# A change to a kernel

A Trainium2 kernel in raw Bass. Each change is traced through the code before it is run; then its result is given, and at the end why.

## The inputs

The reference program's inputs, by name, type and shape:

~~~text
x: float32 [8, 112, 512]
ctx_1024: float32 [8, 375, 256]
L0_attn_wq: float32 [512, 512]
L0_attn_wk: float32 [512, 512]
L0_attn_wv: float32 [512, 512]
L0_attn_wo: float32 [512, 512]
L0_xattn_Wq: float32 [512, 2048]
L0_xattn_Wk: float32 [256, 2048]
L0_xattn_Wv: float32 [256, 2048]
L0_xattn_Wo: float32 [2048, 512]
L0_xattn_gq: float32 [128]
L0_xattn_gk: float32 [128]
L0_ffn_gate_w: float32 [8, 512]
L0_ffn_gate_bias: float32 [8]
L0_ffn_shared_gw: float32 [1408, 512]
L0_ffn_shared_dw: float32 [512, 704]
L0_ffn_up_w: float32 [8, 704, 512]
L0_ffn_down_w: float32 [8, 512, 352]
~~~

## The kernel

This version passes the check below. Parts that the changes do not touch are left out, as marked.

~~~python
from contextlib import ExitStack
import concourse.bass as bass
from concourse import mybir
F32 = mybir.dt.float32
F32R = mybir.dt.float32r
U32 = mybir.dt.uint32
ALU = mybir.AluOpType
ACT = mybir.ActivationFunctionType
AX_X = mybir.AxisListType.X
P = 128
BANK = 512
B, T, D = 8, 112, 512
TOK = B * T
DC = D // P
HALF = B // 2
HT = HALF * T
# ... lines 17 to 19 left out
SA_HEADS, SA_DH, WINDOW = 16, 32, 64
# ... lines 21 to 23 left out
XA_HEADS, XA_DH = 16, 128
KV, CD = 375, 256
CC = CD // P
KT_N = 3
KT = KV // KT_N
KVP = KV + 1
PAIRS = XA_HEADS // 2
PW = 2 * XA_DH
# ... lines 32 to 45 stand in the diff
    eng.wait_ge(sem, i * per + n)
def run_slots(eng, slot, head, lag, groups):
# ... lines 48 to 55 left out
def round_high(pool, hi, raw, zero):
    zeros = zero[0:raw.shape[0], 0:1]
    if len(raw.shape) == 3:
        zeros = zeros.unsqueeze(2)
    return pool.tensor_tensor(hi, raw, zeros.broadcast_to(list(raw.shape)), ALU.add)
def three_products(pe, out, st_hi, st_lo, mv_hi, mv_lo, first, last):
    pe.matmul(out, st_hi, mv_hi, start=first, stop=False)
    pe.matmul(out, st_lo, mv_hi, start=False, stop=False)
    return pe.matmul(out, st_hi, mv_lo, start=False, stop=last)
def layer_norm_stages(env, sem, x, rows, tiles, groups=1):
    st, mv, rstd, half = env["ln_stats"], env["ln_mv"], env["ln_rstd"], env["neg_half"]
    ends = [tiles * (g + 1) // groups for g in range(groups)]
    def stat(dve, t):
        dve.bn_stats(st[0:rows, t, :], x[0:rows, t, :]).then_inc(sem["ln_stat"], 1)
        dve.wait_ge(sem["ln_stat"], t + 1)
        dve.bn_aggr(mv[0:rows, t, :], st[0:rows, t, :]).then_inc(sem["ln_mean"], 1)
    def power(pool, g):
# ... lines 73 to 75 left out
        pool.tensor_scalar(part, mv[0:rows, start:end, 1], LN_EPS, None, ALU.add).then_inc(sem["ln_eps"], 1)
        pool.wait_ge(sem["ln_eps"], g + 1)
        pool.tensor_tensor(part, part, half[0:rows, start:end], ALU.pow).then_inc(sem["ln_pow"], 1)
# ... lines 79 to 83 left out
def turn_stages(nc, env, sem, norm_done, banks):
    resid, hi, lo, ident = env["resid"], env["xT_hi"], env["xT_lo"], env["ident"]
    n = len(banks)
    views = [bank[:, 0:DC * P].rearrange("p (c t) -> p c t", c=DC) for bank in banks]
# ... lines 88 to 94 left out
    def high(act, t):
        act.wait_ge(sem["turned"], t + 1)
        act.copy(hi[:, :, t * P:(t + 1) * P], views[t % n]).then_inc(sem["turn_hi"], 1)
    def low(dve, t):
# ... lines 99 to 109 left out
def land_views(nc):
    def views(user, wanted):
        with ExitStack() as es:
            return {n: es.enter_context(nc.sbuf_tensor(f"{user}_{n}", [P] + shape, dt))[:] for n, shape, dt in wanted}
    v = views("land_xa", [("ctx", [B, 2 * CC, KV], F32R), ("wk_raw", [CC, PW], F32),
                          ("wk_hi", [CC, PW], F32R), ("wk_lo", [CC, PW], F32R), ("wq_raw", [DC, PW], F32),
                          ("wq_hi", [DC, PW], F32R), ("wq_lo", [DC, PW], F32R)])
# ... lines 117 to 124 stand in the diff
    wanted = [("qT_hi", [2, TOK], F32R), ("qT_lo", [2, TOK], F32R), ("q_sq", [2, HT], F32), ("k_sq", [KT_N * PW], F32),
              ("k_hat", [KT_N * PW], F32), ("kT_place", [2 * 2 * KVP], F32), ("nat_raw", [2, KT_N * CD], F32)]
    with ExitStack() as es:
        v = {n: es.enter_context(nc.sbuf_tensor("front_" + n, [P] + shape, dt))[:] for n, shape, dt in wanted}
        for n, shape in (("front_banks", [2, BANK]), ("k01_ps", [BANK])):
            v[n] = es.enter_context(nc.psum_tensor("front_" + n, [P] + shape, F32))[:]
        return v
def expert_views(nc):
    F, E, NB = F32, EXPERTS, SLOT_TILES
    pad = 2 * 2 * TOK + 2 * HT + 2 * 2 * KVP + 2 * KT_N * PW - 2 * HC * TOK - 4 * HT
    front = [("h_hi", [HC, TOK], F32R), ("h_lo", [HC, TOK], F32R), ("silu_g", [2, HT], F), ("h_full", [2, HT], F), ("pad", [pad], F),
# ... lines 136 to 138 left out
    blocks = [("x_nat", [2, D], F), ("xb_hi", [D], F32R), ("xb_lo", [D], F32R),
              ("h_blk", [HPAD], F), ("hT", [2 * P], F), ("h3_hi", [P], F32R), ("h3_lo", [P], F32R), ("logitsT", [TOK], F), ("score", [TILES, E], F), ("chosen", [TILES, E], F),
# ... lines 141 to 143 left out
              ("ends", [E], F), ("starts", [E], F), ("passed", [NB, E], F), ("owner_f", [NB], F), ("owner", [NB], U32),
              ("slots_f", [2 * TILES], F), ("slots", [2 * TILES], U32)]
# ... lines 146 to 152 stand in the diff
                v.setdefault(n, es.enter_context(nc.psum_tensor(f"ex_{raw}_{n}", [P] + shape, F32))[:])
    v["logitsT"] = v["logitsT"][0:2 * E]
    v["gate_hi"], v["gate_lo"] = v["gate_hl"][:, :, 0], v["gate_hl"][:, :, 1]
    return v
def self_attention(nc, env, xT, x, ctxT, wvT, w_quads, w_pairs, ctx_nat, gains):
# ... lines 158 to 162 left out
    with ExitStack() as es:
        def sb(name, shape, dt=F32):
# ... lines 165 to 192 left out
        st, mv, rstd, half = env["ln_stats"], env["ln_mv"], env["ln_rstd"], env["neg_half"]
# ... lines 194 to 203 left out
        PROJ_SLOTS = {0: (4, 7), 1: (7, 10), 2: (10, 15), 3: (15, 16)}
# ... lines 205 to 215 left out
        def copies_in(s):
            first, last = PROJ_SLOTS.get(s - 1, (0, 0))
            late = [last - 1] if last > first else []
            first, last = PROJ_SLOTS.get(s, (0, 0))
# ... lines 220 to 222 left out
        def places(buf, q, b):
# ... lines 224 to 226 left out
            at = b % HALF
# ... lines 228 to 231 left out
        def tile_cols(t):
            at = t * P - (HALF * T if t >= HALF else 0)
# ... lines 234 to 246 left out
        def ctx_part(k):
            half, b = divmod(k, HALF)
            return ctx_raw[:, :, b * KV:(b + 1) * KV], half
        @block.sync
        def _(sp):
# ... lines 252 to 282 left out
        def _(pool):
# ... lines 284 to 339 left out
            for k in (6, 7):
                part, _ = ctx_part(k)
# ... lines 342 to 345 left out
        def _(act):
# ... lines 347 to 450 left out
        def _(dve):
# ... lines 452 to 497 left out
            def context_low(k):
                part, _ = ctx_part(k)
# ... lines 500 to 567 left out
        def _(pe):
# ... lines 569 to 614 left out
            def scores(u):
# ... lines 616 to 619 left out
                for r in range(QUAD):
                    rows = slice(r * SA_DH, (r + 1) * SA_DH)
# ... lines 622 to 663 left out
                               wo_part(qk_lo, q), q == 0, q == QUADS - 1).then_inc(sem["y_ready"], 1)
# ... lines 665 to 676 left out
                pe.matmul(tile_bank(b - 1)[:], oT_lo[:, q, cols], wo_part(qk_hi, q), start=False, stop=False).then_inc(sem["y_ready"], 1)
# ... lines 678 to 749 left out
            for t in range(2):
                cols = slice(t * KT, (t + 1) * KT)
                for c in range(CC):
                    mm = three_products(pe, env["k01_ps"][0:KT, t * PW:(t + 1) * PW], ctx[:, 1, c, cols], ctx[:, 1, CC + c, cols],
# ... lines 754 to 764 stand in the diff
    ctx = env["ctx"]
    norm, ahead = env["cross_norm"], env["ex_first"]
    ln_stat, ln_power, ln_apply = layer_norm_stages(env, norm, resid, P, TILES, groups=TILES)
    with ExitStack() as es:
        def sb(name, shape, dt=F32):
            return es.enter_context(nc.sbuf_tensor("xa_" + name, shape, dt))
        def ps(name, shape):
            return es.enter_context(nc.psum_tensor("xa_" + name, shape, F32))
        v = expert_views(nc)
# ... lines 774 to 783 stand in the diff
        top_w, total, mix, over, run = v["top_w"], v["total"], v["mix"], v["over"], v["run"]
        n_tiles, ends, starts, passed = v["n_tiles"], v["ends"], v["starts"], v["passed"]
        owner_f, owner, slots_f, slots = v["owner_f"], v["owner"], v["slots_f"], v["slots"]
        gu_ps, et_ps, ey_ps = v["gu_ps"], v["et_ps"], v["ey_ps"]
        h3_hi, h3_lo = v["h3_hi"], v["h3_lo"]
        THIRD = slice(UNIT_W - D, UNIT_W)
        rest = HID - 2 * P
        first_down_ps = [ey_ps[:, 0], ey_ps[:, 1], gu_ps[:, 0, 0], gu_ps[:, 0, 1], gu_ps[:, 1, 0], gu_ps[:, 1, 1], ey_ps[:, 0]]
        sb("front", [P, FRONT])
# ... lines 793 to 820 left out
        names = """wv_loaded wo_loaded pads_set wv_hi_done wv_lo_done wo_hi_done wo_lo_done
# ... lines 822 to 824 left out
            y_ready y_added nat_raw_1_loaded nat_hi_done nat_lo_done nat_0_stored nat_1_stored nat_0_loaded nat_1_loaded""".split()
        sem = {n: es.enter_context(nc.semaphore("xa_" + n)) for n in names}
        sem.update(env["xa_first"])
        names_x = """gate_loaded consts_set more_consts gate_hi_done gate_lo_done logitsT_ready logitsT_copied logits_ready logits_added
            logits_exp router places_ready owner_ready slots_ready cleared xb_turned xb_hi_done xb_lo_done
            up_ready silu_done mul_done h_hi_done h_lo_done h_turned
            hT_done h3_hi_done h3_lo_done third_hi_done third_lo_done y_ready y_taken y_stored combined stored""".split()
        names_x += [f"{part}_{k}_loaded" for part in ("up", "down") for k in range(1, RING)]
        names_x += [f"x_{k}_loaded" for k in range(2)] + [f"y_{k}_stored" for k in range(2)]
        names_x += [f"scattered_{t}" for t in range(TILES)]
        names_x += [f"got_{k}" for k in range(2 * TILES)]
        xs = {n: es.enter_context(nc.semaphore("ex_" + n)) for n in names_x + LN_SEMS}
        xs.update(env["ex_first"])
# ... lines 838 to 843 stand in the diff
            return 0 if u == 0 else TILES + u - 1
        SPARE = (LAST_U - 2) % RING
        def got_at(n):
            return got[:, n, :] if n < 6 else raw[SPARE][:, (n - 6) * D:(n - 5) * D]
# ... lines 848 to 851 left out
        def split_hi(pool, i, q, name, raw, hi, done, per, count):
            hold(pool, sem[name + "_loaded"], i, 16, 16 * (q + 1))
            hold(pool, sem[done], i, per, count)
            round_high(pool, hi[:], raw[:], env["zero"]).then_inc(sem[name + "_hi_done"], 1)
        def split_lo(dve, i, q, name, raw, hi, lo):
            hold(dve, sem[name + "_hi_done"], i, 1, q + 1)
            dve.tensor_tensor(lo[:], raw[:], hi[:].bitcast(F32), ALU.subtract).then_inc(sem[name + "_lo_done"], 1)
# ... lines 859 to 879 left out
        def joined_cols(j):
            at = j % HALF * 2 * T
# ... lines 882 to 893 left out
        def first_low(eng, c, done):
            eng.wait_ge(sem["k_ready"], 2 * (N - 2 + c // 2))
            eng.wait_ge(xs["up_hi_done"], c + 1)
# ... lines 897 to 899 left out
        def _(sp):
            loads = ((wk_raw, "wk", slice(4 * PW, 6 * PW)), (wv_raw, "wv", slice(6 * PW, 8 * PW)),
                     (wq_raw, "wq", slice(0, 4 * PW)), (wo_raw, "wo", slice(8 * PW, 12 * PW)))
            def load_raw(u):
                if u >= 2:
                    sp.wait_ge(sem["nat_lo_done"], u - 1)
                sp.dma_start(nat_raw[0:KT, u % 2], ctx_nat[u // 2, :, u % 2, :]).then_inc(sem[f"nat_raw_{u % 2}_loaded"], 16)
            def store_nat(u):
                sp.wait_ge(sem["nat_lo_done"], u + 1)
                sp.dma_start(ctx_split[u // 2, :, :, u % 2, :], nat[0:KT, u % 2].bitcast(F32)).then_inc(sem[f"nat_{u % 2}_stored"], 16)
            def load_nat(b, i, u):
                hold(sp, sem["c_ready"], i, B, u - 1)
                sp.dma_start(nat[0:KT, b % 2].bitcast(F32), ctx_split[b // 2, :, :, b % 2, :]).then_inc(sem[f"nat_{b % 2}_loaded"], 16)
            def load_weights(q, name):
                raw, cols = {name: (raw, cols) for raw, name, cols in loads}[name]
                if not isinstance(q, int) or q > 0:
                    sp.wait_ge(sem[name + "_lo_done"], q)
                sp.dma_start(raw[:, :, :].rearrange("p a n -> p (a n)"), w_pairs[q, :, cols]).then_inc(sem[name + "_loaded"], 16)
            def clear(g):
                sp.dma_start(sorted_x.rearrange("(g j p) n -> g p j n", g=CLEARS, p=P)[g],
                             y_sb[:, 0, :].unsqueeze(1).broadcast_to([P, NB // CLEARS, D])).then_inc(xs["cleared"], 16)
# ... lines 921 to 923 left out
            sp.sem_clear(range(ended[0], ended[-1] + 1))
# ... lines 925 to 936 left out
            sp.dma_start(gate_w, gateT).then_inc(xs["gate_loaded"], 16)
            sp.dma_start(gate_b, gate_bias.partition_broadcast(P)).then_inc(xs["gate_loaded"], 16)
# ... lines 939 to 954 left out
            sp.dma_start(raw[0][:, UP], w_units[UNIT_A, :, UP]).then_inc(xs["up_0_loaded"], 16)
            load_nat(2, 0, N - B + 2)
            sp.wait_ge(sem["k_ready"], 2 * (N - B + 3))
            sp.dma_start(raw[0][:, DOWN], w_units[UNIT_A, :, DOWN]).then_inc(xs["down_0_loaded"], 16)
            for u in range(N - B + 3, N):
                load_nat(u % B, 0, u)
            def load_up(u, unit):
                if u == RING:
                    sp.wait_ge(xs["up_lo_v"], 2)
# ... lines 964 to 980 stand in the diff
                    sp.wait_ge(xs["xb_turned"], j - 1)
                sp.dma_start(x_nat[:, j % 2, :], sorted_x[j * P:(j + 1) * P, :]).then_inc(xs[f"x_{j % 2}_loaded"], 16)
            def store_y(j):
                sp.wait_ge(xs["y_taken"], TILES + j + 1)
                sp.dma_start(sorted_y[j * P:(j + 1) * P, :], y_sb[:, j % 2, :]).then_inc(xs[f"y_{j % 2}_stored"], 16)
            for u in (1, 2):
                unit = unit_of(u)
                load_up(u, unit)
                load_down(u, unit)
# ... lines 990 to 1006 left out
            for t in range(TILES):
                sp.wait_ge(xs["ln_done"], t + 1)
                sp.dma_start(flat[t * P:(t + 1) * P, :], resid[:, t, :]).then_inc(xs["stored"], 16)
            sp.wait_ge(xs["stored"], 16 * TILES)
        @block.gpsimd
        def _(pool):
# ... lines 1013 to 1092 left out
                    query_scale(i, m)
            query_scale(0, 0, HALF)
# ... lines 1095 to 1103 stand in the diff
                ln_apply(pool, t)
            ln_apply(pool, 0)
# ... lines 1106 to 1113 left out
            pool.memset(h_blk[:, HID:HPAD], 0.0).then_inc(xs["consts_set"], 1)
# ... lines 1115 to 1117 left out
            for t in range(TILES):
                for k in range(2):
                    at = k * TILES + t
# ... lines 1121 to 1126 left out
            for n in range(GATHERS):
                t, k = divmod(n, 2)
                at = k * TILES + t
                pool.indirect_dma_start(got_at(n), None, sorted_y,
                                        bass.IndirectOffsetOnAxis(ap=slots[:, at:at + 1], axis=0)).then_inc(xs[f"got_{n}"], 16)
# ... lines 1132 to 1134 left out
        def _(act):
            def queries_out(i, p):
# ... lines 1137 to 1140 left out
                act.activation(q_sq[:, h, :], y_ps[:, 0:HT], ACT.Square).then_inc(sem["q_sq_done"], 1)
            def context_high(u):
# ... lines 1143 to 1145 left out
                act.copy(cT_hi[:, :, :, u % 2 * T:(u % 2 + 1) * T], c_view).then_inc(sem["cT_hi_done"], CC)
            def slot(s, i):
                u = s - 3
                if 0 <= u < N:
# ... lines 1150 to 1153 left out
                    for c in range(CC if u in PAIRED else 0):
                        hold(act, sem["c_ready" if c else "c0_ready"], i, B, u + 1)
                        act.copy(cT_hi[:, c, :, u % 2 * T:(u % 2 + 1) * T], c_pair[c][:, 0]).then_inc(sem["cT_hi_done"], 1)
                        if has_pair(u, c):
                            hold(act, sem["cT_lo_done"], i, B, u)
                            act.copy(c_second[:, c], c_pair[c][:, 1]).then_inc(sem["c_second_done"], 1)
# ... lines 1160 to 1165 left out
                if 0 <= u < N:
                    hold(act, sem["kT_ready"], i, B, u + 1)
                    act.copy(kT_hi[:, :, 0:KV], turn_ps[:, :, 0:KV]).then_inc(sem["kT_hi_done"], 1)
# ... lines 1169 to 1173 left out
                if 0 <= u < B:
                    act.wait_ge(sem[f"nat_raw_{u % 2}_loaded"], 16 * (u // 2 + 1))
# ... lines 1176 to 1178 left out
                    act.copy(nat[0:KT, u % 2, 0], nat_raw[0:KT, u % 2]).then_inc(sem["nat_hi_done"], 1)
                u = s - 2
                if 0 <= u < N:
                    hold(act, sem["probsT_ready"], i, B, u + 1)
                    hold(act, sem["c_ready"], i, B, u)
                    act.copy(probsT_hi[0:KT], turn_ps[0:KT, :, 0:KT_N * T]).then_inc(sem["probsT_hi_done"], 1)
# ... lines 1185 to 1194 left out
                if j is not None:
                    hold(act, sem["o_ready"], i, HALF, j + 1)
                    hold(act, sem["y_ready"], i, TILES, TILES * (j // HALF - 1) + min(2 * (j % HALF) + 2, TILES))
                    act.copy(oT_hi[:, :, joined_cols(j)], o_view).then_inc(sem["oT_hi_done"], 1)
# ... lines 1199 to 1201 left out
                if s in (N - 4, N - 3):
                    act.wait_ge(xs["up_0_loaded"], 16)
                    act.wait_ge(sem["k_ready"], 2 * s)
                    for c in (0, 1) if s == N - 4 else (2, 3):
                        act.copy(up_hi[:, c, :], raw[0][:, c * CHUNK:(c + 1) * CHUNK]).then_inc(xs["up_hi_done"], 1)
            act.wait_ge(sem["gain_ready"], 1)
            run_slots(act, slot, HEAD, 0, PAIRS)
            def up_high(u):
# ... lines 1210 to 1234 stand in the diff
                act.wait_ge(xs["y_ready"], TILES + max(j - 1, 0))
                act.copy(down_hi[0:rest, j % 2 * D:(j % 2 + 1) * D], raw[u % RING][0:rest, THIRD]).then_inc(xs["third_hi_done"], 1)
            def hidden_out(j):
                act.wait_ge(xs["h_turned"], j + 1)
                act.copy(hT[:], et_ps[:, 1, 0:2 * P]).then_inc(xs["hT_done"], 1)
                act.copy(h3_hi[0:rest], et_ps[0:rest, 1, 2 * P:3 * P]).then_inc(xs["h3_hi_done"], 1)
            def block_x(j):
# ... lines 1242 to 1244 left out
                act.copy(xb_hi[:], et_ps[:, 0, :]).then_inc(xs["xb_hi_done"], 1)
            def probs_high(u):
                act.wait_ge(sem["probsT_ready"], u + 1)
                act.wait_ge(sem["c_ready"], u)
                act.copy(probsT_hi[0:KT], turn_ps[0:KT, :, 0:KT_N * T]).then_inc(sem["probsT_hi_done"], 1)
            def output_high(j, view):
                act.wait_ge(sem["o_ready"], j + 1)
                act.copy(oT_hi[:, :, joined_cols(j)], view).then_inc(sem["oT_hi_done"], 1)
# ... lines 1253 to 1255 left out
            act.copy(kT_hi[:, :, 0:KV], turn_ps[:, :, 0:KV]).then_inc(sem["kT_hi_done"], 1)
# ... lines 1257 to 1269 left out
            act.wait_ge(sem["y_ready"], TILES * (PAIRS - 1) + TILES - 2)
# ... lines 1271 to 1275 left out
            for g in range(2):
                act.wait_ge(xs["logitsT_ready"], g + 1)
                act.copy(logitsT[:, g * HT:(g + 1) * HT], et_ps[0:2 * E, g, 0:HT]).then_inc(xs["logitsT_copied"], 1)
# ... lines 1279 to 1288 left out
            for j in range(NB):
# ... lines 1290 to 1292 left out
                act.activation(silu_g[:, n % 2, 0:HID], gu_ps[:, n % 2, 0, 0:HID], ACT.Silu).then_inc(xs["silu_done"], 1)
# ... lines 1294 to 1305 left out
        def _(dve):
# ... lines 1307 to 1313 left out
            def square_sum(i, s, second):
# ... lines 1315 to 1317 left out
                at = KT_N * T if second else KVP
# ... lines 1319 to 1358 left out
                    hold(dve, sem["y_ready"], i, TILES, tiles_by(u))
# ... lines 1360 to 1416 left out
            dve.wait_ge(sem["gain_ready"], 1)
            first_square_sums()
# ... lines 1419 to 1427 stand in the diff
                if j >= 1:
                    dve.wait_ge(xs["up_ready"], UPS + j)
# ... lines 1430 to 1436 stand in the diff
                count[0] += 1
# ... lines 1438 to 1480 left out
            def weigh():
# ... lines 1482 to 1486 left out
                step(dve.reciprocal(total[:, 1, :], total[:, 0, :]))
# ... lines 1488 to 1507 stand in the diff
                dve.wait_ge(xs["y_ready"], n + 1)
                if base == 0:
                    dve.wait_ge(xs[f"scattered_{t}"], 32)
                if base > 0:
                    dve.wait_ge(xs["combined"], 2 * t + 2)
                bank = first_down_ps[t] if base == 0 else ey_ps[:, n % 2, :]
                dve.tensor_tensor(resid[:, t, :], resid[:, t, :], bank, ALU.add).then_inc(xs["y_taken"], 1)
            def take(j):
                n = TILES + j
                dve.wait_ge(xs["y_ready"], n + 1)
# ... lines 1518 to 1521 left out
                dve.tensor_copy(y_sb[:, j % 2, :], ey_ps[:, n % 2, :]).then_inc(xs["y_taken"], 1)
            def third_low(j):
                u = j + 1
                part = down_hi[0:rest, j % 2 * D:(j % 2 + 1) * D]
                dve.wait_ge(xs["third_hi_done"], j + 1)
                dve.tensor_tensor(down_lo[0:rest, j % 2 * D:(j % 2 + 1) * D], raw[u % RING][0:rest, THIRD], part.bitcast(F32),
                                  ALU.subtract).then_inc(xs["third_lo_done"], 1)
            def hidden_third_low(j):
                dve.wait_ge(xs["h3_hi_done"], j + 1)
                dve.tensor_tensor(h3_lo[0:rest], et_ps[0:rest, 1, 2 * P:3 * P], h3_hi[0:rest].bitcast(F32),
                                  ALU.subtract).then_inc(xs["h3_lo_done"], 1)
            def combine(n):
                t, k = divmod(n, 2)
                dve.wait_ge(xs[f"got_{n}"], 16)
                dve.wait_ge(xs["y_taken"], t + 1)
                if k == 1:
                    dve.wait_ge(xs["combined"], n)
                dve.scalar_tensor_tensor(out=resid[:, t, :], in0=got_at(n), scalar=mix[:, k, t:t + 1],
                                         in1=resid[:, t, :], op0=ALU.mult, op1=ALU.add).then_inc(xs["combined"], 1)
# ... lines 1541 to 1548 left out
            def add(t, bank):
                dve.wait_ge(sem["y_ready"], TILES * (PAIRS - 1) + t + 1)
                dve.tensor_tensor(resid[:, t, :], resid[:, t, :], bank[:], ALU.add).then_inc(sem["y_added"], 1)
# ... lines 1552 to 1642 left out
        def _(pe):
# ... lines 1644 to 1659 left out
            def turn_squares(i, s, second):
# ... lines 1661 to 1663 left out
                at, b = KT_N * T if second else KVP, m % 2 * 2 + second
# ... lines 1665 to 1742 left out
            def slot(s, i):
# ... lines 1744 to 1750 left out
                if 0 <= u < N:
# ... lines 1752 to 1757 left out
                    for h in range(2):
                        for t in range(KT_N):
                            at = (2 * t + h) * XA_DH
# ... lines 1761 to 1773 left out
                        mm.then_inc(sem["y_ready"], 1)
# ... lines 1775 to 1844 left out
            def places():
# ... lines 1846 to 1851 left out
                              picked[:, t, :].unsqueeze(1).broadcast_to([P, later, E]), start=False, stop=(t == TILES - 2))
                pe.matmul(et_ps[:, 1, 0:TILES * E], every[:], picked[:].rearrange("p t e -> p (t e)"), start=True,
# ... lines 1854 to 1868 stand in the diff
                mm.then_inc(xs["up_ready"], 1)
            def dense_down(unit, t, base):
                n = base + t
                if t == 0:
                    pe.wait_ge(xs["down_lo_done"], unit + 1)
                    pe.wait_ge(xs["h_lo_done"], unit * UPS + HC)
                if t == HT // P:
                    pe.wait_ge(xs["h_lo_done"], unit * UPS + UPS)
                if base == 0:
                    bank = first_down_ps[t]
                    if t in (2, 4):
                        pe.wait_ge(xs["mul_done"], UPS - 2 + t // 2)
                    if t == TILES - 1:
                        pe.wait_ge(xs["y_taken"], 1)
                else:
# ... lines 1884 to 1893 stand in the diff
                if j >= 1:
                    pe.wait_ge(xs["xb_lo_done"], j)
# ... lines 1896 to 1898 left out
            def block_up(j):
                u, n = j + 1, UPS + j
                pe.wait_ge(xs["mul_done"], n - 1)
                if j < 2:
                    pe.wait_ge(xs["y_taken"], 2 * j + 4)
# ... lines 1904 to 1906 left out
                for d in range(DC):
                    x_hi, x_lo = xb_hi[:, d * P:(d + 1) * P], xb_lo[:, d * P:(d + 1) * P]
                    for half in range(2):
                        w = slice(half * HID, (half + 1) * HID)
                        w_lo = slice(d * CHUNK + half * HID, d * CHUNK + (half + 1) * HID)
# ... lines 1912 to 1914 left out
            def turn_hidden(j):
                pe.wait_ge(xs["mul_done"], UPS + j + 1)
                if j >= 1:
                    pe.wait_ge(xs["hT_done"], j)
                    pe.wait_ge(xs["h3_lo_done"], j)
# ... lines 1920 to 1922 left out
            def block_down(j):
                u, n = j + 1, TILES + j
                pe.wait_ge(xs["hT_done"], j + 1)
                pe.wait_ge(xs[f"down_{u % RING}_loaded"], 16 * (u // RING + 1))
                pe.wait_ge(xs["y_taken"], n - 1)
# ... lines 1928 to 1930 left out
                pe.wait_ge(xs["h3_lo_done"], j + 1)
                pe.wait_ge(xs["third_lo_done"], j + 1)
                third = slice(j % 2 * D, (j % 2 + 1) * D)
                three_products(pe, ey_ps[:, n % 2, :], h3_hi[0:rest], h3_lo[0:rest], down_hi[0:rest, third], down_lo[0:rest, third],
                               False, True).then_inc(xs["y_ready"], 1)
            def output(t, bank):
# ... lines 1937 to 1940 left out
                mm.then_inc(sem["y_ready"], 1)
# ... lines 1942 to 1953 left out
            for h in range(2):
                for t in range(KT_N):
                    at = (2 * t + h) * XA_DH
# ... lines 1957 to 2012 left out
            for j in range(NB):
# ... lines 2014 to 2017 left out
                    dense_down(0, TILES - 1, 0)
# ... lines 2019 to 2026 stand in the diff
            block_down(NB - 1)
            for k in range(1, UPS):
# ... lines 2029 to 2035 stand in the diff
    with ExitStack() as es:
        def sb(name, shape, dt=F32):
            return es.enter_context(nc.sbuf_tensor(name, shape, dt))
        env = {
            "resid": sb("resid", [P, TILES, D]),
            "xT_hi": sb("xT_hi", [P, DC, TOK], F32R),
            "xT_lo": sb("xT_lo", [P, DC, TOK], F32R),
            "ident": sb("ident", [P, P]),
            "neg_half": sb("neg_half", [P, 8]),
            "ones": sb("ones", [P, 2]),
            "zero": sb("zero", [P, 1]),
            "ln_stats": sb("ln_stats", [P, B, 6]),
            "ln_mv": sb("ln_mv", [P, B, 2]),
            "ln_rstd": sb("ln_rstd", [P, B]),
        }
        env["gain_in"], env["gain"] = sb("gain_in", [P, 2]), sb("gain", [P, 1])
        env.update(land_views(nc))
        sb("land", [P, LAND_XA])
        for n in ("k_ss", "k_ms", "k_inv", "sum_eps"):
            env[n] = sb(n, [P, 2 * KT_N])
        env.update(front_views(nc))
# ... lines 2057 to 2063 stand in the diff
    from concourse.bass_utils import run_bass_kernel_spmd
    a = {k: np.asarray(v) for k, v in inputs.items()}
    def chunks(w):
        return w.reshape(w.shape[0] // P, P, w.shape[1]).transpose(1, 0, 2)
# ... lines 2068 to 2070 left out
    for q in range(QUADS):
        rows = slice(q * P, (q + 1) * P)
# ... lines 2073 to 2075 left out
    for q in range(PAIRS):
        cols = slice(q * PW, (q + 1) * PW)
        pairs.append(np.concatenate([chunks(a["L0_xattn_Wq"][:, cols]).reshape(P, -1),
                                     chunks(a["L0_xattn_Wk"][:, cols]).reshape(P, -1),
                                     chunks(a["L0_xattn_Wv"][:, cols]).reshape(P, -1),
                                     chunks(a["L0_xattn_Wo"][cols]).reshape(P, -1)], axis=1))
    shared_gw, shared_dw = a["L0_ffn_shared_gw"], a["L0_ffn_shared_dw"]
    def unit(up, down):
# ... lines 2084 to 2093 stand in the diff
        "ctxT": chunks(ctx.reshape(B * KV, CD).T),
        "ctx_nat": ctx.reshape(B // 2, 2, KT_N, KT, CD).transpose(0, 3, 1, 2, 4).reshape(B // 2, KT, 2, KT_N * CD),
        "wvT": chunks(a["L0_attn_wv"].T),
        "w_quads": np.stack(quads),
        "w_pairs": np.stack(pairs),
        "gains": np.stack([a["L0_xattn_gq"], a["L0_xattn_gk"]], axis=1),
# ... lines 2100 to 2105 stand in the diff
    aps = [nc.dram_tensor(k, v.shape, mybir.dt.from_np(v.dtype), kind="ExternalInput").ap() for k, v in arrays.items()]
    out = nc.dram_tensor("out", (B, T, D), F32, kind="ExternalOutput").ap()
    decoder_layer(nc, *aps, out)
    r = run_bass_kernel_spmd(nc, [arrays], core_ids=[0])
    return r.results[0]["out"]
~~~

## The check

Each version is built for the chip and then run in the instruction-level simulator with its race detector on. The run must end, and the outputs must be finite and agree with the reference within bounds. A version can fail by a data race, a semaphore race, a deadlock, NaN or inf, wrong values, a read of memory that it has not written, or a refusal by the build. The simulator fills memory that was never written with NaN and refuses most reads of bytes that still belong to an earlier tile.

## Change 1, to the kernel above

~~~diff
--- before.py
+++ after.py
@@ -32,14 +32,17 @@
 XA_SCALE = float(XA_DH) ** -0.5
 EXPERTS, HID, SHARED = 8, 352, 704
 UNITS_E = EXPERTS + SHARED // HID
-HID_TILES = [(0, P), (P, P), (2 * P, HID - 2 * P)]
-HC = len(HID_TILES)
+HC = -(-HID // P)
 UPS = 2 * HC
 TILES = TOK // P
 UNIT_W = DC * 2 * HID + HC * D
 CHUNK = 2 * HID
 SLOT_TILES = 2 * TOK // P + EXPERTS - 1
 HPAD = HC * P
+WIDE = 2 * HPAD
+WIDE_W = DC * WIDE + HC * D
+HALF_P = P // 2
+FIRST_HID = SHARED - HPAD
 def hold(eng, sem, i, per, n):
     if isinstance(i, int) and i * per + n <= 0:
         return
@@ -117,8 +120,9 @@
     v.update(views("land_sa", [("pad", [LAND_CTX], F32), ("w_raw", [2, 2, D], F32), ("wv_raw", [DC, D], F32)]))
     v.update(views("land_wv", [("half", [LAND_CTX // 2], F32), ("wv_hi", [DC, D], F32R), ("wv_lo", [DC, D], F32R)]))
     v.update(views("land_low", [("low_0", [UNIT_W], F32R)]))
-    v.update(views("land_ex", [("raw_0", [UNIT_W], F32), ("up_hi", [DC, CHUNK], F32R), ("up_lo", [DC, CHUNK], F32R),
+    v.update(views("land_ex", [("raw_0", [UNIT_W], F32), ("up_wide", [DC, WIDE], F32R), ("up_lo", [DC, CHUNK], F32R),
                                ("down_hi", [HC * D], F32R), ("down_lo", [HC * D], F32R), ("got", [6, D], F32)]))
+    v["up_hi"] = v["up_wide"][:, :, 0:CHUNK]
     return v
 FRONT = 2 * 2 * TOK + 2 * HT + 2 * KT_N * PW
 def front_views(nc):
@@ -146,7 +150,7 @@
     v = {}
     for raw, dt in (("raw", F32), ("low", F32R)):
         with ExitStack() as es:
-            for n, shape, kind in front + [(raw, [2, UNIT_W], dt)] + blocks:
+            for n, shape, kind in front + [(raw, [2, WIDE_W], dt)] + blocks:
                 part = es.enter_context(nc.sbuf_tensor(f"ex_{raw}_{n}", [P] + shape, kind))[:]
                 v.setdefault(n, part)
             for n, shape in (("gu_ps", [2, 2, BANK]), ("et_ps", [2, BANK]), ("ey_ps", [2, BANK])):
@@ -754,11 +758,11 @@
                                         env["wk_hi"][:, c, :], env["wk_lo"][:, c, :], c == 0, c == CC - 1)
             mm.then_inc(first["k_ready"], 1)
     return sorted(handle.num for handle in sem.values())
-def cross_and_experts(nc, env, w_pairs, ctx_nat, ctx_split, gateT, gate_bias, w_units, sorted_x, sorted_y, out, ended):
+def cross_and_experts(nc, env, w_pairs, ctx_nat, ctx_split, gateT, gate_bias, w_units, w_last, sorted_x, sorted_y, out, ended):
     LAG, HEAD = 5, B + 4
     N = PAIRS * B
     E, NB = EXPERTS, SLOT_TILES
-    UNIT_A, UNIT_B = EXPERTS, EXPERTS + 1
+    UNIT_A = EXPERTS
     LAST_U = NB + 1
     RING = 3
     resid, xT_hi, xT_lo, ident = env["resid"], env["xT_hi"], env["xT_lo"], env["ident"]
@@ -774,10 +778,11 @@
         h_hi, h_lo, silu_g, h_full, y_sb = v["h_hi"], v["h_lo"], v["silu_g"], v["h_full"], v["y_sb"]
         gate_w, gate_b, gate_hi, gate_lo, gate_hl = (v[n] for n in "gate_w gate_b gate_hi gate_lo gate_hl".split())
         before, every, iota_e, level, upto, iota_j = (v[n] for n in "before every iota_e level upto iota_j".split())
+        assert LAST_U % 2 == 0 and LAST_U % RING == 1
         raw = [env["raw_0"], v["raw"][:, 0], v["raw"][:, 1]]
         low = [env["low_0"], v["low"][:, 0], v["low"][:, 1]]
         up_hi, up_lo, down_hi, down_lo, got = (env[n] for n in "up_hi up_lo down_hi down_lo got".split())
-        high = [up_hi, up_lo]
+        high, up_wide = [up_hi, up_lo], env["up_wide"]
         x_nat, xb_hi, xb_lo, h_blk, hT, logitsT = v["x_nat"], v["xb_hi"], v["xb_lo"], v["h_blk"], v["hT"], v["logitsT"]
         score, chosen, onehot, weighed = v["score"], v["chosen"], v["onehot"], v["weighed"]
         picked, slot_of, top_v, top_i, top_f = v["picked"], v["slot_of"], v["top_v"], v["top_i"], v["top_f"]
@@ -838,6 +843,14 @@
         out_stat, out_power, out_apply = layer_norm_stages(env, xs, resid, P, TILES, groups=TILES)
         GATHERS = 2 * TILES
         UP, DOWN = slice(0, DC * CHUNK), slice(DC * CHUNK, UNIT_W)
+        UP_LAST, DOWN_LAST = slice(0, DC * WIDE), slice(DC * WIDE, WIDE_W)
+        def rows_of(unit, c):
+            return slice(HALF_P, P) if (unit, c) == (0, HC - 1) else slice(0, P)
+        def up_cols(u, c):
+            n = WIDE if u == LAST_U else CHUNK
+            return slice(c * n, (c + 1) * n)
+        def high_of(u, c):
+            return up_wide[:, c, :] if u == LAST_U else high[u % 2][:, c, :]
         def ups_before(u):
             return 0 if u == 0 else min(UPS + u - 1, UPS + NB)
         def downs_before(u):
@@ -964,17 +977,25 @@
                     sp.wait_ge(xs["up_lo_g"], 2)
                 if u > RING:
                     sp.wait_ge(xs["up_ready"], ups_before(u - RING + 1))
-                sp.dma_start(raw[u % RING][:, UP], w_units[unit, :, UP]).then_inc(xs[f"up_{u % RING}_loaded"], 16)
+                if u == LAST_U:
+                    sp.dma_start(raw[u % RING][:, UP], w_last[:, UP]).then_inc(xs[f"up_{u % RING}_loaded"], 16)
+                else:
+                    sp.dma_start(raw[u % RING][:, UP], w_units[unit, :, UP]).then_inc(xs[f"up_{u % RING}_loaded"], 16)
             def load_down(u, unit):
                 if u == RING:
                     sp.wait_ge(xs["down_lo_done"], 1)
                 if u > RING:
                     sp.wait_ge(xs["y_ready"], downs_before(u - RING + 1))
-                sp.dma_start(raw[u % RING][:, DOWN], w_units[unit, :, DOWN]).then_inc(xs[f"down_{u % RING}_loaded"], 16)
+                if u == LAST_U:
+                    sp.dma_start(raw[u % RING][:, UP.stop:UP_LAST.stop], w_last[:, UP.stop:UP_LAST.stop]).then_inc(
+                        xs[f"up_{u % RING}_loaded"], 16)
+                    sp.dma_start(raw[u % RING][:, DOWN_LAST], w_last[:, DOWN_LAST]).then_inc(xs[f"down_{u % RING}_loaded"], 16)
+                else:
+                    sp.dma_start(raw[u % RING][:, DOWN], w_units[unit, :, DOWN]).then_inc(xs[f"down_{u % RING}_loaded"], 16)
             sp.wait_ge(xs["owner_ready"], 1)
             def unit_of(u):
                 if u == LAST_U:
-                    return UNIT_B
+                    return None
                 return sp.value_load(owner[0:1, u - 1:u], min_val=0, max_val=EXPERTS - 1)
             def load_x(j):
                 if j >= 2:
@@ -1095,9 +1116,9 @@
             run_slots(pool, slot, HEAD, 0, PAIRS)
             def up_low(u):
                 for c in (2, 3):
-                    cols = slice(c * CHUNK, (c + 1) * CHUNK)
+                    cols = up_cols(u, c)
                     pool.wait_ge(xs["up_hi_done"], DC * u + c + 1)
-                    pool.tensor_tensor(low[u % RING][:, cols], raw[u % RING][:, cols], high[u % 2][:, c, :].bitcast(F32),
+                    pool.tensor_tensor(low[u % RING][:, cols], raw[u % RING][:, cols], high_of(u, c).bitcast(F32),
                                        ALU.subtract).then_inc(xs["up_lo_g"], 1)
             def normalise(t):
                 ln_power(pool, t)
@@ -1210,25 +1231,27 @@
                 act.wait_ge(xs[f"up_{u % RING}_loaded"], 16 * (u // RING + 1))
                 act.wait_ge(xs["up_ready"], ups_before(max(u - 1, 1)))
                 for c in range(DC):
-                    act.copy(high[u % 2][:, c, :], raw[u % RING][:, c * CHUNK:(c + 1) * CHUNK]).then_inc(xs["up_hi_done"], 1)
+                    if u == LAST_U and c == DC - 1:
+                        act.wait_ge(xs[f"up_{u % RING}_loaded"], 16 * (u // RING + 2))
+                    act.copy(high_of(u, c), raw[u % RING][:, up_cols(u, c)]).then_inc(xs["up_hi_done"], 1)
             def down_high(unit, u):
                 act.wait_ge(xs[f"down_{u % RING}_loaded"], 16 * (u // RING + 1))
                 if unit == 1:
                     act.wait_ge(xs["y_ready"], TILES + NB)
-                act.copy(down_hi, raw[u % RING][:, DOWN]).then_inc(xs["down_hi_done"], 1)
+                act.copy(down_hi, raw[u % RING][:, DOWN_LAST if u == LAST_U else DOWN]).then_inc(xs["down_hi_done"], 1)
             def silu(k, base):
-                m = HID_TILES[k % HC][1]
+                rows = rows_of(min(base, 1), k % HC)
                 act.wait_ge(xs["up_ready"], base + k + 1)
                 if base + k >= 2:
                     act.wait_ge(xs["mul_done"], base + k - 1)
-                act.activation(silu_g[0:m, (base + k) % 2, :], gu_ps[0:m, (base + k) % 2, 0, 0:HT], ACT.Silu).then_inc(xs["silu_done"], 1)
+                act.activation(silu_g[rows, (base + k) % 2, :], gu_ps[0:P - rows.start, (base + k) % 2, 0, 0:HT], ACT.Silu).then_inc(xs["silu_done"], 1)
             def hidden_high(unit, k):
                 g, c = divmod(k, HC)
-                m = HID_TILES[c][1]
+                rows = rows_of(unit, c)
                 act.wait_ge(xs["mul_done"], k + 1 if unit == 0 else UPS + NB + k + 1)
                 if unit == 1 and k == 0:
                     act.wait_ge(xs["y_ready"], TILES)
-                act.copy(h_hi[0:m, c, g * HT:(g + 1) * HT], h_full[0:m, k % 2, :]).then_inc(xs["h_hi_done"], 1)
+                act.copy(h_hi[rows, c, g * HT:(g + 1) * HT], h_full[rows, k % 2, :]).then_inc(xs["h_hi_done"], 1)
             def third_high(j):
                 u = j + 1
                 act.wait_ge(xs[f"down_{u % RING}_loaded"], 16 * (u // RING + 1))
@@ -1419,9 +1442,9 @@
             run_slots(dve, slot, HEAD, 0, PAIRS)
             def up_low(u, *chunks):
                 for c in chunks or (0, 1):
-                    cols = slice(c * CHUNK, (c + 1) * CHUNK)
+                    cols = up_cols(u, c)
                     dve.wait_ge(xs["up_hi_done"], DC * u + c + 1)
-                    dve.tensor_tensor(low[u % RING][:, cols], raw[u % RING][:, cols], high[u % 2][:, c, :].bitcast(F32),
+                    dve.tensor_tensor(low[u % RING][:, cols], raw[u % RING][:, cols], high_of(u, c).bitcast(F32),
                                       ALU.subtract).then_inc(xs["up_lo_v"], 1)
             def block_low(j):
                 dve.wait_ge(xs["xb_hi_done"], j + 1)
@@ -1430,7 +1453,7 @@
                 dve.tensor_tensor(xb_lo[:], et_ps[:, 0, :], xb_hi[:].bitcast(F32), ALU.subtract).then_inc(xs["xb_lo_done"], 1)
             def down_low(unit, u):
                 dve.wait_ge(xs["down_hi_done"], unit + 1)
-                dve.tensor_tensor(down_lo, raw[u % RING][:, DOWN], down_hi.bitcast(F32),
+                dve.tensor_tensor(down_lo, raw[u % RING][:, DOWN_LAST if u == LAST_U else DOWN], down_hi.bitcast(F32),
                                   ALU.subtract).then_inc(xs["down_lo_done"], 1)
             count = [0]
             def step(ins):
@@ -1488,20 +1511,19 @@
                 for k in range(2):
                     step(dve.tensor_tensor(mix[:, k, :], top_w[:, k, :], total[:, 1, :], ALU.mult))
             def gated(k, base):
-                m = HID_TILES[k % HC][1]
+                rows = rows_of(min(base, 1), k % HC)
                 n = base + k
                 dve.wait_ge(xs["silu_done"], n + 1)
                 shared = k if base == 0 else UPS + k
                 if shared >= 2:
                     dve.wait_ge(xs["h_lo_done"], shared - 1)
-                dve.tensor_tensor(h_full[0:m, k % 2, :], silu_g[0:m, n % 2, :], gu_ps[0:m, n % 2, 1, 0:HT],
+                dve.tensor_tensor(h_full[rows, k % 2, :], silu_g[rows, n % 2, :], gu_ps[rows, n % 2, int(rows.start == 0), 0:HT],
                                   ALU.mult).then_inc(xs["mul_done"], 1)
             def hidden_low(unit, k):
                 g, c = divmod(k, HC)
-                m = HID_TILES[c][1]
-                cols = slice(g * HT, (g + 1) * HT)
+                rows, cols = rows_of(unit, c), slice(g * HT, (g + 1) * HT)
                 dve.wait_ge(xs["h_hi_done"], unit * UPS + k + 1)
-                dve.tensor_tensor(h_lo[0:m, c, cols], h_full[0:m, k % 2, :], h_hi[0:m, c, cols].bitcast(F32),
+                dve.tensor_tensor(h_lo[rows, c, cols], h_full[rows, k % 2, :], h_hi[rows, c, cols].bitcast(F32),
                                   ALU.subtract).then_inc(xs["h_lo_done"], 1)
             def add_shared(t, base):
                 n = base + t
@@ -1854,15 +1876,14 @@
                           stop=True).then_inc(xs["places_ready"], 1)
             def dense_up(k, base, w_hi, w_lo, between=None):
                 g, c = divmod(k, HC)
-                at, m = HID_TILES[c]
                 n = base + k
                 if n >= 2:
                     pe.wait_ge(xs["mul_done"], n - 1)
                 cols = slice(g * HT, (g + 1) * HT)
-                for half in range(2):
-                    w = slice(half * HID + at, half * HID + at + m)
+                for half in range(1 if (base, c) == (0, HC - 1) else 2):
+                    w = slice((2 * c + half) * P, (2 * c + half + 1) * P)
                     for d in range(DC):
-                        mm = three_products(pe, gu_ps[0:m, n % 2, half, 0:HT], w_hi[:, d, w], w_lo[:, d, w],
+                        mm = three_products(pe, gu_ps[:, n % 2, half, 0:HT], w_hi[:, d, w], w_lo[:, d, w],
                                             xT_hi[:, d, cols], xT_lo[:, d, cols], d == 0, d == DC - 1)
                         if between is not None and (half, d) == (1, 1):
                             between()
@@ -1884,10 +1905,10 @@
                     bank = ey_ps[:, n % 2, :]
                     pe.wait_ge(xs["y_taken"], n - 1)
                 cols = slice(t * P, (t + 1) * P)
-                for c, (_, m) in enumerate(HID_TILES):
-                    w = slice(c * D, (c + 1) * D)
-                    mm = three_products(pe, bank, h_hi[0:m, c, cols], h_lo[0:m, c, cols],
-                                        down_hi[0:m, w], down_lo[0:m, w], c == 0, c == HC - 1)
+                for c in range(HC):
+                    w, rows = slice(c * D, (c + 1) * D), rows_of(unit, c)
+                    mm = three_products(pe, bank, h_hi[rows, c, cols], h_lo[rows, c, cols], down_hi[rows, w], down_lo[rows, w],
+                                        c == 0, c == HC - 1)
                 mm.then_inc(xs["y_ready"], 1)
             def turn_block(j):
                 pe.wait_ge(xs[f"x_{j % 2}_loaded"], 16 * (j // 2 + 1))
@@ -2019,8 +2040,8 @@
                 else:
                     block_down(j - 1)
                 turn_hidden(j)
-            last_hi = high[LAST_U % 2]
-            last_lo = low[LAST_U % RING][:, UP].rearrange("p (a n) -> p a n", a=DC)
+            last_hi = up_wide
+            last_lo = low[LAST_U % RING][:, UP_LAST].rearrange("p (a n) -> p a n", a=DC)
             pe.wait_ge(xs["up_lo_v"], 2 * (LAST_U + 1))
             pe.wait_ge(xs["up_lo_g"], 2 * (LAST_U + 1))
             dense_up(0, UPS + NB, last_hi, last_lo)
@@ -2029,7 +2050,7 @@
                 dense_up(k, UPS + NB, last_hi, last_lo)
             for t in range(TILES):
                 dense_down(1, t, TILES + NB)
-def decoder_layer(nc, xT, x, ctxT, ctx_nat, wvT, w_quads, w_pairs, gains, gateT, gate_bias, w_units, out):
+def decoder_layer(nc, xT, x, ctxT, ctx_nat, wvT, w_quads, w_pairs, gains, gateT, gate_bias, w_units, w_last, out):
     sorted_x = nc.dram_tensor("sorted_x", (SLOT_TILES * P, D), F32, kind="Internal").ap()
     sorted_y = nc.dram_tensor("sorted_y", (SLOT_TILES * P, D), F32, kind="Internal").ap()
     ctx_split = nc.dram_tensor("ctx_split", (B // 2, KT, 2, 2, KT_N * CD), F32, kind="Internal").ap()
@@ -2057,7 +2078,7 @@
         for group, wanted in (("cross_norm", LN_SEMS + TURN_SEMS), ("xa_first", XA_FIRST_SEMS), ("ex_first", EX_FIRST_SEMS)):
             env[group] = {n: es.enter_context(nc.semaphore(f"{group}_{n}")) for n in wanted}
         ended = self_attention(nc, env, xT, x, ctxT, wvT, w_quads, w_pairs, ctx_nat, gains)
-        cross_and_experts(nc, env, w_pairs, ctx_nat, ctx_split, gateT, gate_bias, w_units, sorted_x, sorted_y, out, ended)
+        cross_and_experts(nc, env, w_pairs, ctx_nat, ctx_split, gateT, gate_bias, w_units, w_last, sorted_x, sorted_y, out, ended)
 def kernel(**inputs):
     import numpy as np
     import concourse.bacc as bacc
@@ -2084,10 +2105,15 @@
         tail = np.zeros((HC * P - HID, D), down.dtype)
         return np.concatenate([chunks(up).reshape(P, -1), chunks(np.concatenate([down, tail], axis=0)).reshape(P, -1)], axis=1)
     units = [unit(a["L0_ffn_up_w"][e].T, a["L0_ffn_down_w"][e].T) for e in range(EXPERTS)]
-    for s in range(SHARED // HID):
-        rows = slice(s * HID, (s + 1) * HID)
-        gu = np.concatenate([shared_gw[SHARED:][rows], shared_gw[:SHARED][rows]], axis=0)
-        units.append(unit(gu.T, shared_dw.T[rows]))
+    gate_up = np.stack([shared_gw[SHARED:].T, shared_gw[:SHARED].T], axis=1)
+    def interleaved(rows):
+        return np.concatenate([gate_up[:, :, c:min(c + P, rows.stop)].reshape(D, -1) for c in range(rows.start, rows.stop, P)], axis=1)
+    whole, half = FIRST_HID // P * P, FIRST_HID % P
+    up = np.concatenate([interleaved(slice(0, FIRST_HID)), np.zeros((D, CHUNK - 2 * FIRST_HID), shared_gw.dtype)], axis=1)
+    down = np.concatenate([shared_dw.T[:whole], np.zeros((P - half, D), shared_dw.dtype), shared_dw.T[whole:FIRST_HID]], axis=0)
+    units.append(np.concatenate([chunks(up).reshape(P, -1), chunks(down).reshape(P, -1)], axis=1))
+    last = np.concatenate([chunks(interleaved(slice(FIRST_HID, SHARED))).reshape(P, -1),
+                           chunks(shared_dw.T[FIRST_HID:]).reshape(P, -1)], axis=1)
     arrays = {
         "xT": chunks(x.reshape(TOK, D).T),
         "x_rows": x.reshape(TILES, P, D).transpose(1, 0, 2),
@@ -2100,6 +2126,7 @@
         "gateT": chunks(a["L0_ffn_gate_w"].T),
         "gate_bias": a["L0_ffn_gate_bias"],
         "w_units": np.stack(units),
+        "w_last": last,
     }
     arrays = {"in_" + k: np.ascontiguousarray(v) for k, v in arrays.items()}
     nc = bacc.Bacc("TRN2", target_bir_lowering=False, num_devices=1)
~~~

### Trace

1. The diff, hunk by hunk.
- Constants: HC = -(-352//128) = 3, as before; WIDE = 768, WIDE_W = 4·768 + 3·512 = 4608, HALF_P = 64, FIRST_HID = 704 − 384 = 320.
- land_views: `up_hi` [DC, 704] becomes a slice of `up_wide` [DC, 768].
- expert_views: the two-unit ring tensor grows from 2·UNIT_W to 2·WIDE_W.
- cross_and_experts: `w_last` argument, an assert, `high`/`up_wide`, helpers `rows_of`, `up_cols`, `high_of`.
- load_up/load_down: the last unit loads in three DMAs on `up_1_loaded`, `up_1_loaded`, `down_1_loaded`.
- pool, act and dve `up_low`/`up_high`, `down_high`, `down_low`: last-unit columns.
- silu, hidden_high, gated, hidden_low: row slices.
- dense_up, dense_down: interleaved weights, one or two halves, row slices.
- Host: unit 8 has 320 hidden rows, `w_last` has 384.

2. Constants and ring. TOK = 896, TILES = 7, SLOT_TILES = 14 + 7 = 21, so LAST_U = 22, even, and 22 % 3 = 1. The assert holds. UNIT_W = 4·704 + 3·512 = 4352. UP = 0:2816, DOWN = 2816:4352, UP_LAST = 0:3072, DOWN_LAST = 3072:4608. `raw[1]` is `v["raw"][:, 0]`, now 4608 wide, so the last unit fits. SPARE = (22−2) % 3 = 2, another slot. `got_at(n)` with n up to 13 reads columns up to 8·512 = 4096, inside 4608.

3. Space. `up_wide` adds 4·64·4 = 1024 bytes in the land_ex overlay; the ring adds 2·256·4 = 2048 bytes. Does the overlay outgrow its reserved region? land_views opens each group in its own stack, and afterwards `sb("land", [P, LAND_XA])` reserves LAND_XA words; its definition stands in the left-out lines 99 to 109. The ex group, in words, is 4352 + 3072 + 2816 + 1536 + 1536 + 3072 = 16384. The land_xa group is ctx 8·4·375 = 12000, wk 3·2·256 = 1536, wq 3·4·256 = 3072, in all 16608. So the group moves from 16128 to 16384, still 224 words below 16608.

4. Does the shifted placement overlap live early data? `up_lo`, `down_hi`, `down_lo` and `got` shift by 256 words. Early ctx occupies words 0 to 12000. `raw_0` is 0:4352, `up_wide` 4352:7424, `up_lo` 7424:10240, `down_hi` 10240:11776, `down_lo` 11776:13312, `got` 13312:16384. The ctx halves are [B, 2·CC, KV], batch b at words b·1500. Before, `up_hi` was 4352:7168 and is written in slots N−4 and N−3 while ctx is still being read.

5. That needs the batch order. `up_hi` strided now by 768: chunk c at 4352 + 768c : +704. Chunks 0 and 1: 4352:5056 and 5120:5824, previously 4352:5056 and 5056:5760. Batch 2 is 3000:4500, batch 3 is 4500:6000. Chunks 2, 3: 5888:6592 and 6656:7360, previously 5760:6464 and 6464:7168. Batch 4 is 6000:7500. Act waits `k_ready >= 2*s`: slot s = N−4 needs 2(N−4), keys of units through N−5 done, whose batches are 0 to 3 (N−5 is batch 3). Chunk 0 and 1 end at 5824 < 6000. At s = N−3, keys of units through N−4 (batch 4) are done; chunk 3 ends at 7360 < 7500. Both close.

6. The low parts of unit 0 go to `up_lo`, which has shifted as step 4 says. `first_low` waits `k_ready` 2(N−2+c//2), and `up_hi_done`. `up_lo` as `high[1]` at 7424:10240 is written by up_high(1), whose call site is left out; its old range was 7168:9984, batches 4 to 6; the new one ends at 10240, still in batch 6 (9000:10500). `down_hi` old 9984:11520 and new 10240:11776 both touch batches 6 and 7, and `down_lo` new 11776:13312 touches batch 7 and wk_raw, wk_hi (12000:12512, 12512:13024), wk_lo 13024:13536; the old range 11520:13056 stopped just inside wk_lo by 32 words. wk_lo was touched already. `got` new 13312:16384: wk_lo, wq; old began 13056. wk parts are dead once keys are finished. wq_lo ends at 16608. No new partner appears.

7. The expert_views ring. Front group: h_hi 3·896 = 2688, h_lo 2688, silu_g 896, h_full 896, pad. Pad = 2·2·896 + 2·448 + 1504 + 1536 − 5376 − 1792 = 3584+896+1504+1536−7168 = 352, unchanged. So the ring begins after the cross-attention front. The blocks after it shift 512 words. Whatever overlays this region in the cross phase is in left-out lines 793 to 820; `sb("front", [P, FRONT])` is followed by unseen allocations. FRONT = 3584 + 896 + 1536 = 6016. Raw tensors then hold raw[1] and raw[2] in memory of cross tensors such as nat or weights. Old ring ran 8704 words. Do loads for u = 1, 2 come after the cross phase releases that space? Those waits, and which cross tensors lie under, cannot be seen. The total is unseen as well, growth 3 KiB at most.

8. Loads of the last unit. load_up(22): waits `up_ready >= ups_before(20)` = min(6+19, 27) = 25. This makes block_up of u = 19 (the 19th block, UPS+19 = 25) done, so raw[1] up part is free; low[1] too. First DMA writes 0:2816 only, leaving 2816:4352 for unit 19's down part. load_down(22) waits `y_ready >= downs_before(20)`, then writes 2816:3072 and 3072:4608. These were unit 19's down columns, read by block_down(18) from raw[1] directly and by third_high and third_low(18), which block_down waits on. Columns above 4352 were never used. The third part `THIRD` 3840:4352 is covered likewise.

9. Semaphore values of `up_1_loaded`. Units 1, 4, ..., 22: unit 22 is the eighth, 22//3 = 7, first wait 16·8 = 128, second 16·9 = 144. The first wait for 128: two DMAs of unit 22 share the semaphore. Could the second's increments fill the first's count? That second DMA is issued in load_down(22), after a wait on `y_ready` but with no wait for the first's completion. Prior value is 112. The act wait of 128 may then be met by a mixture: first DMA at 15 of 16 and second at 1. This is exactly the hazard the Trainium skill's DMA page gives: "two DMAs in flight share one semaphore", where a wait for 16·(k+1) can pass before the first has landed.

10. Is there anything that orders them? SP issues load_up(22), then load_down(22), whose own wait `y_ready >= downs_before(20)` = 7 + 19 = 26 concerns block_down(18). Does `y_ready` at that count imply that DMA 1 landed or act had passed the 128 wait? up_high(22) on act is reached at some later loop trip; block_down(18) depends on unit 19's data only, `hT_done`, h3 and third parts. DMA 1 is gated on block_up(18), and block_down(18) follows by a turn and hidden copies. Nothing in load_down mentions `up_hi_done` of unit 22. So the second DMA is in flight possibly beside the first, and act's wait of 128 with later increments to 144 can be met by different increments.

11. Do earlier users of the pattern show whether two DMAs on one semaphore are tolerated? `gate_loaded` takes two DMAs, but consumers that wait for the sum 32 are safe on any mixture; wait 128 of 144 is an intermediate value. `stored` is waited only at the total. `scattered_{t}` is waited at 32. Every ring semaphore is separated: unit u+3 load waits on up_ready of unit u, which needs its landing. The new code is the first printed partial wait.

12. Correction check: could act have passed wait 128 before load_down's `y_ready` wait? up_high(22) itself waits `up_ready >= ups_before(21)` = 26, i.e. block_up(19), after its load wait. y_ready for block_down(18) is issued on PE after block_up(19) (order: block_up(j), block_down(j−1), turn_hidden(j)). Act waits for loaded 128 first in program order, but block_down(18) needs no act wait after up_high(22) unless up_high(22) precedes hidden_out(18) on act; up_high(22) would belong to a trip around j = 19 or 20. The act loop is left out at 1279 to 1305. The printed waits give no such edge.

13. Columns and zero region, remaining places. dense_up for base 0: c = 2 uses only half 0, w = 512:640, gate 64 columns then up 64 (interleaved(256:320) gives 64 gate, 64 up). Output partitions 0:64 gate, 64:128 up. `silu` for k%3 = 2: rows 64:128, input gu_ps[0:64], output silu_g[64:128], both starts legal multiples of 32. `gated`: silu_g[64:128] times gu_ps[64:128, half 0]: `int(rows.start == 0)` = 0. Correct. `between` fires at (half, d) == (1, 1), if passed for c = 2 it would never fire; the call sites are left out.

14. Down: tail of unit 8 has 64 zero rows then 64 real rows in chunk 2; dense_down uses partitions 64:128 for all four operands, same K. down width 256+64+64 = 384 rows, 1536 columns; total 4352. `w_last`: 768·4 + 1536 = 4608. Base for unit 1 is UPS+NB = 27, rows_of(1, c) gives full. h_hi rows 0:64 of c = 2 are first written by unit 1 before reading. Up weight for unit 8: 2·320 = 640 plus 64 zeros = 704. Good.

15. Pool up_low(22) chunk 3 waits up_hi_done 4·22+4, after act's 144 wait; chunk 2 ends at 2304 < 2816, inside DMA 1. high_of(22) writes up_wide; `high[0]` last used by unit 20, covered by up_ready 26; stride 768 ends before up_lo. Numerically correct on ordered schedules.

16. Weighing. The values, shapes and space trace clean as far as printed. The outstanding fault is the shared `up_1_loaded`: waits of 128 and 144 with two unordered DMAs, a wait different increments can meet. It is met at act's last up_high. The forecast is a semaphore race. The doubt is an act order in unseen lines that would tie the second issue behind the first wait.

Verdict before the run: it fails with a semaphore race (chance of passing: 36 in 100).

### Result

The version failed with a semaphore race.

~~~text
SemaphoreRace: Activation (I-5166) waits for semaphore $180 ex_up_1_loaded >= 128, which can be met by SP (I-3460) (incremented it to 128) and also by SP (I-3481) (incremented it to 144): on hardware the wait may pass after either.
~~~

## Trying a fix

Step 9 found this: I-3460 is load 22's first DMA, I-3481 its second, and I-5166 is act's wait for 128 on `ex_up_1_loaded`. A repair can count the late columns elsewhere; adjoining `DOWN_LAST`, they can travel in its DMA on `down_1_loaded`.

~~~diff
--- before.py
+++ after.py
@@ -988,7 +988,5 @@
                     sp.wait_ge(xs["y_ready"], downs_before(u - RING + 1))
                 if u == LAST_U:
-                    sp.dma_start(raw[u % RING][:, UP.stop:UP_LAST.stop], w_last[:, UP.stop:UP_LAST.stop]).then_inc(
-                        xs[f"up_{u % RING}_loaded"], 16)
-                    sp.dma_start(raw[u % RING][:, DOWN_LAST], w_last[:, DOWN_LAST]).then_inc(xs[f"down_{u % RING}_loaded"], 16)
+                    sp.dma_start(raw[u % RING][:, UP.stop:WIDE_W], w_last[:, UP.stop:WIDE_W]).then_inc(xs[f"down_{u % RING}_loaded"], 16)
                 else:
                     sp.dma_start(raw[u % RING][:, DOWN], w_units[unit, :, DOWN]).then_inc(xs[f"down_{u % RING}_loaded"], 16)
@@ -1233,5 +1231,5 @@
                 for c in range(DC):
                     if u == LAST_U and c == DC - 1:
-                        act.wait_ge(xs[f"up_{u % RING}_loaded"], 16 * (u // RING + 2))
+                        act.wait_ge(xs[f"down_{u % RING}_loaded"], 16 * (u // RING + 1))
                     act.copy(high_of(u, c), raw[u % RING][:, up_cols(u, c)]).then_inc(xs["up_hi_done"], 1)
             def down_high(unit, u):
~~~

Unit 22 now adds 16 once to each semaphore, so both reach 128 with one DMA behind that step. Columns 2816:4608 arrive together, and `down_high` keeps its wait of 128. The DMA stays behind the same `y_ready` wait, and no semaphore or space is added. The remaining risk is a hidden second fault, such as an unseen `between` call or an overlay in left-out lines; a pass is likely. Chance of passing: 85 in 100.

The patched version passed the check.

The patch cures the fault: each count in `up_high` for unit 22 now has one DMA behind it. It keeps the wide last unit and gives up one overlap: the copy of chunk 3 now waits for the down columns as well. The run confirms that the merged DMA and the changed wait pass together; neither was run alone, and the patched version was not run on a chip. No other printed place needs the same mend.

## Why change 1 failed

The rule is the message's own, and the Trainium skill's DMA page gives the hardware side, as step 9 says. An increment that a wait does not count is safe when ordered after the wait, or after the increments that the wait counted; here it was neither. A chip would be exposed too, since Act could copy columns of `raw[1]` that had not landed; not run there. Before the change, `up_ready` waits kept the loads on `up_1_loaded` apart, one DMA per unit.

The trace in hindsight. The forecast was right. Steps 9 and 10 decided it. Step 9 holds, and so does step 10 but for one detail: `block_down(18)` does not depend on unit 19's data only, since it also waits for `y_taken`. Step 11 rests partly on a guess, since the wait on `gate_loaded` is not printed. It is also too general: unit 3's up load waits for `up_lo_v` and `up_lo_g`, and the down loads of later units for `y_ready`, not for `up_ready`. Step 12 rests on Act's left-out block loop; the message settles it, since it finds the pair unordered. The patched version, with the same larger buffers and row slices, settles for the check the open space doubt of step 7 and the unseen `between` calls of step 13. Step 7 is wrong that the waits before the loads of units 1 and 2 cannot be seen: `sp.wait_ge(xs["owner_ready"], 1)` stands in the diff ahead of them, though what raises `owner_ready` is left out.

To carry over. When a load is split into two DMAs on one semaphore, check every wait for a count below the total: unless something orders the second DMA's increments after that wait or after the first DMA's, make that wait ask for the total, or count the second piece on another semaphore, where no wait can mistake it for a different load.
